# A change to a kernel

A Trainium2 kernel in raw Bass. Each change is traced through the code before it is run; then its result is given, and at the end why.

## The inputs

From the reference program:

~~~python
kernel_name = 'mk_seq_preln_d1_jaxref_r4_92ee07'
_drawn_inputs = setup_inputs
def setup_inputs(seed: int=0):
    np.random.seed(seed)
    _w = jnp.asarray
    def _L0_attn_setup():
        import jax, jax.numpy as jnp
        import numpy as np
        B, L, IN_DIM = (4, 512, 256)
        H, D = (16, 64)
        OUT_DIM = 256
        key = jax.random.key(seed)
        k1, k2, k3 = jax.random.split(key, 3)
        inputs = jax.random.normal(k1, (B, L, IN_DIM), dtype=jnp.float32)
        W_qkv = jax.random.normal(k2, (IN_DIM, 3 * H * D), dtype=jnp.float32) * IN_DIM ** (-0.5)
        W_out = jax.random.normal(k3, (H * D, OUT_DIM), dtype=jnp.float32) * (H * D) ** (-0.5)
        return {'inputs': inputs, 'W_qkv': W_qkv, 'W_out': W_out}
    _L0_attn_in = _L0_attn_setup()
    def _L0_ffn_setup():
        import jax, jax.numpy as jnp
        import numpy as np
        ALPHA = 1.0
        key = jax.random.key(seed)
        ks = jax.random.split(key, 7)
        B, S, IN, OUT = (8, 2048, 256, 256)
        RANK, DDIM, UDIM = (4, 100, 50)
        return {'hidden_states': jax.random.normal(ks[0], (B, S, IN), dtype=jnp.float32), 'W': jax.random.normal(ks[1], (OUT, IN), dtype=jnp.float32) * 0.02, 'b': jax.random.normal(ks[2], (OUT,), dtype=jnp.float32) * 0.02, 'lora_down': jax.random.normal(ks[3], (RANK, DDIM), dtype=jnp.float32) * 0.1, 'lora_up': jax.random.normal(ks[4], (UDIM, RANK), dtype=jnp.float32) * 0.1, 'down_aux': jax.random.normal(ks[5], (DDIM, IN), dtype=jnp.float32) * 0.03, 'up_aux': jax.random.normal(ks[6], (OUT, UDIM), dtype=jnp.float32) * 0.03}
    _L0_ffn_in = _L0_ffn_setup()
    _d = {'L0_attn_inputs': _L0_attn_in['inputs'], 'L0_attn_W_qkv': _L0_attn_in['W_qkv'], 'L0_attn_W_out': _L0_attn_in['W_out'], 'L0_ffn_W': _L0_ffn_in['W'], 'L0_ffn_b': _L0_ffn_in['b'], 'L0_ffn_lora_down': _L0_ffn_in['lora_down'], 'L0_ffn_lora_up': _L0_ffn_in['lora_up'], 'L0_ffn_down_aux': _L0_ffn_in['down_aux'], 'L0_ffn_up_aux': _L0_ffn_in['up_aux']}
    _x0 = _d['L0_attn_inputs']
    _d['L0_attn_inputs'] = jax.random.normal(jax.random.fold_in(jax.random.key(seed), 1), (2, 2048, 256), dtype=_x0.dtype)
    del _x0
    return _d
def setup_inputs(seed=0):
    import zlib
    import numpy as np
    out = dict(_drawn_inputs(seed))
    spreads = {}
    factors = {'L0_ffn_b': 2.939,
     'L0_ffn_lora_down': 3.004,
     'L0_ffn_lora_up': 3.341,
     'L0_ffn_down_aux': 3.105,
     'L0_ffn_up_aux': 3.089}
    for name, (base, spread) in spreads.items():
        noise = np.random.default_rng([zlib.crc32(name.encode()), seed]).standard_normal(out[name].shape)
        drawn = base * np.exp(spread * noise) if base else spread * noise
        out[name] = jnp.asarray(drawn.astype(out[name].dtype))
    for name, factor in factors.items():
        out[name] = (out[name] * factor).astype(out[name].dtype)
    return out
~~~

## The kernel

This version passes the check below. Parts that the changes do not touch are left out, as marked.

~~~python
from contextlib import ExitStack
import concourse.bass as bass
from concourse import mybir
P = 128
F32 = mybir.dt.float32
F32R = mybir.dt.float32r
BF16 = mybir.dt.bfloat16
ALU = mybir.AluOpType
ACT = mybir.ActivationFunctionType
AX = mybir.AxisListType
HEADS = 16
TILE = 512
NB = TILE // P
EPS = 1e-5
LOWEST = -3.0e38
def halves(ap):
    return ap.bitcast(F32)
# ... lines 18 to 29 left out
def wait_apart(eng, sem, value, other, least):
    value = value if isinstance(value, int) else eng.to_reg(value)
    eng.wait_ge(other, least)
    eng.wait_ge(sem, value)
def project_qkv(nc, x, w_qkv, q_t, k_t, v, consts):
    tokens, cin = x.shape
    C = cin // P
    hd = w_qkv.shape[1] // 3
    tiles = tokens // TILE
    QK = 2 * hd // P
    VH = hd // TILE
# ... lines 41 to 48 left out
    with ctx:
        sb = lambda name, shape, dt=F32: ctx.enter_context(nc.sbuf_tensor("a_" + name, shape, dt))
        sem = lambda name: ctx.enter_context(nc.semaphore("a_" + name))
# ... lines 52 to 65 left out
        turned = ctx.enter_context(nc.psum_tensor("a_turned", [P, C, TILE], F32))
# ... lines 67 to 87 left out
        with nc.Block() as block:
# ... lines 89 to 157 left out
            def empty(eng, e, T, g):
# ... lines 159 to 161 left out
                copy = nc.scalar.copy if e == 0 else nc.vector.tensor_copy
# ... lines 163 to 198 left out
            def _(dve):
# ... lines 200 to 203 left out
                def variances(T, u, loads):
                    dve.wait_ge(x_loaded[u], loads * 16)
                    for n in range(NB):
                        last = nc.vector.bn_stats(stats[u][:, n, :], x_in[u][:, n, :])
                    last.then_inc(stats_done, 1)
                    wait_apart(dve, stats_done, T * LINKS + 1, x_loaded[0], 16)
                    for n in range(NB):
                        last = nc.vector.bn_aggr(mean_var[u][:, n, :], stats[u][:, n, :])
                    last.then_inc(stats_done, 1)
# ... lines 213 to 215 left out
                def normalise(T, u):
# ... lines 217 to 219 left out
                    for n in range(NB):
                        last = nc.vector.tensor_scalar(x_norm[u][:, n, :], x_in[u][:, n, :], mean_var[u][:, n, 0:1],
                                                       rstd[u][:, n:n + 1], ALU.subtract, ALU.mult)
                    last.then_inc(normalised, 1)
                def turn(T, u):
                    dve.wait_ge(xt_hi_ready, T + 1)
                    nc.vector.tensor_tensor(xt_lo[u][:], turned[:], halves(xt_hi[u][:]),
                                            ALU.subtract).then_inc(xt_lo_ready, 1)
                def low_part(p):
                    dve.wait_ge(w_hi_ready, p + 1)
                    nc.vector.tensor_tensor(w_lo[:, :, w_cols(p)], w_raw[:, :, w_cols(p)],
                                            halves(w_hi[:, :, w_cols(p)]), ALU.subtract).then_inc(w_lo_ready, 1)
# ... lines 232 to 252 left out
def spread_chunks(units, chunks, nb, recip_parts, first=3, margin=5):
    def width(t, j):
        return 2 * (TILE - max(0, j - nb * t) * P)
    def cost(k):
        ib, c = chunks[k]
# ... lines 258 to 269 left out
    for s in range(len(units)):
        have += room[s] * scale
        mine = []
# ... lines 273 to 281 left out
def attention(nc, q_t, k_t, v, o_t, w_out, batches, scale, consts):
    hd, tokens = q_t.shape
    L = tokens // batches
    D = hd // HEADS
    assert 2 * D == P and batches == 2
# ... lines 287 to 301 stand in the diff
    DIAG = NB * TI
    LAST_ITEM = 2 * PAIRS - 1
    starts = {NB * t * (t + 1) // 2: t for t in range(TI)}
    def late_tile(n, s, previous):
        t = starts.get(s)
        if t is None or (t == 0 and not previous):
            return []
        return [(n, t - 1)] if t else [(n - 1, TI - 1)]
# ... lines 310 to 328 stand in the diff
        o_raw = [sb(f"o_raw{i}", [P, TILE]) for i in range(2)]
        o_norm = sb("o_norm", [P, TILE])
        recip = sb("recip", [P, TILE])
        part_max = sb("part_max", [P, 2, KB, CMAX])
        neg_max = sb("neg_max", [P, P])
        max_rows = sb("max_rows", [P, P], F32R)
        scores = [ps(f"scores{i}", [P, 2, TILE]) for i in range(2)]
        rowwise = ps("rowwise", [P, 2, TILE])
# ... lines 337 to 350 stand in the diff
        max_turned = sem("max_turned")
        max_rows_ready = sem("max_rows_ready")
# ... lines 353 to 359 stand in the diff
        denom_made = sem("denom_made")
        o_copied = sem("o_copied")
        recip_ready = sem("recip_ready")
# ... lines 363 to 403 stand in the diff
                    sp.dma_start(v_in[b][:], src).then_inc(v_loaded[b], 16)
                def store_o(n, item, t):
                    pair, b = item
                    wait_apart(sp, o_ready, n * TI + t + 1 + 2, o_stored, 1)
# ... lines 408 to 446 stand in the diff
                item(0, 0, True, True, False)
                with sp.Fori(0, PAIRS - 2) as pair:
                    item(pair, 1, True, True)
                    item(pair + 1, 0, True, True)
                item(PAIRS - 2, 1, True, True)
                item(PAIRS - 1, 0, True, False)
                item(PAIRS - 1, 1, False, False)
                store_o(2 * PAIRS - 1, (PAIRS - 1, 1), TI - 1)
                sp.wait_ge(o_stored, 16 * TI * 2 * PAIRS + 1)
# ... lines 456 to 501 stand in the diff
                def pv_unit(n, u, s):
                    t, j = units[s]
                    off = off_of(t, j)
                    if s == 0:
# ... lines 506 to 557 stand in the diff
                with pe.Fori(0, PAIRS - 1) as pair:
                    item(pair, 1, True)
                    item(pair + 1, 0, True)
                item(PAIRS - 1, 1, False)
# ... lines 562 to 576 stand in the diff
                    act.wait_ge(scores_made, n * U + s + 1)
                    act.wait_ge(pv_done, n * U + s + 1)
                    tp, jp = units[s - PR]
                    if s < PR or jp >= NB * tp:
                        before = s + DIAG - NB * TI if s < PR else NB * tp + jp - NB * tp + NB
                        act.wait_ge(dve_added, n * DIAG + before + 1)
# ... lines 583 to 585 left out
                    nc.scalar.activation(probs[s % PR][:, :, off:], scores[s % 2][:, :, off:], ACT.Exp,
                                         scale=scale).then_inc(exp_done, 1)
                def copy_o(n, t):
                    slot = [s for s, (a, _) in enumerate(units) if a == t][-1]
                    act.wait_ge(pv_done, n * U + slot + 1 + PR)
                    act.wait_ge(o_ready, n * TI + t + 1)
                    nc.scalar.copy(o_raw[t % 2][:], o_acc[:]).then_inc(o_copied, 1)
                def item(pair, u, following, previous=True):
                    n = pair * 2 + u
                    for s, (t, j) in enumerate(units):
                        exponentials(n, s)
                        if s == 0 and following:
                            act.wait_ge(scores_made, n * U + 1)
# ... lines 599 to 614 stand in the diff
                    item(pair + 1, 0, True)
                item(PAIRS - 1, 1, False)
# ... lines 617 to 631 stand in the diff
                    dve.wait_ge(max_turned, m + 1)
                    nc.vector.tensor_copy(max_rows[:], rowwise[:, 0, 0:P]).then_inc(max_rows_ready, 1)
                def add_unit(n, s):
# ... lines 635 to 641 stand in the diff
                    if d == 0:
                        adds = sum(NB * q - 1 for q in range(1, t + 1))
                        dve.wait_ge(pool_added, n * POOL_ADDS + adds + 1)
                        nc.vector.tensor_tensor(sum_dve[t % 2][:], sum_pool[:], probs[s % PR][:],
                                                ALU.add).then_inc(dve_added, 1)
                        return
                    dve.wait_ge(dve_added, n * DIAG + NB * t + d + NB)
                    nc.vector.tensor_tensor(sum_dve[t % 2][:, :, off:], sum_dve[t % 2][:, :, off:], probs[s % PR][:, :, off:],
                                            ALU.add).then_inc(dve_added, 1)
                def reciprocals(n, t, part, parts):
                    if part == 0:
                        dve.wait_ge(denom_made, n * TI + t + 1)
                        dve.wait_ge(o_ready, n * TI + t + 2)
                    cols = slice(part * TILE // parts, (part + 1) * TILE // parts)
                    last = nc.vector.reciprocal(recip[:, cols], denom[:, cols])
                    if part == parts - 1:
                        last.then_inc(recip_ready, 1)
                def item(pair, u, following, previous=True):
                    n = pair * 2 + u
# ... lines 661 to 679 stand in the diff
                dve.sem_inc(dve_added, NB)
                dve.sem_inc(recip_ready, 1)
# ... lines 682 to 699 stand in the diff
                with dve.Fori(0, PAIRS - 1) as pair:
                    item(pair, 1, True)
                    item(pair + 1, 0, True)
                item(PAIRS - 1, 1, False)
                reciprocals(LAST_ITEM, TI - 1, 0, 1)
            @block.gpsimd
            def _(pool):
                def normalise(n, t):
                    pool.wait_ge(recip_ready, n * TI + t + 2)
# ... lines 709 to 726 stand in the diff
                                first = probs[(s - 1) % PR][:]
                            else:
                                pool.wait_ge(pool_added, n * POOL_ADDS + adds + 1)
                                first = sum_pool[:]
                            nc.gpsimd.tensor_tensor(sum_pool[:], first, probs[s % PR][:], ALU.add
                                                    ).then_inc(pool_added, 1)
# ... lines 733 to 754 stand in the diff
    rank, udim = up_t.shape
    ddim = down_aux.shape[0]
    tokens, cin = x.shape
    hd = o_t.shape[0]
    KC = hd // P
    C = cin // P
    tiles = tokens // TILE
    ctx = ExitStack()
    with ctx:
        sb = lambda name, shape, dt=F32: ctx.enter_context(nc.sbuf_tensor("c_" + name, shape, dt))
        sem = lambda name: ctx.enter_context(nc.semaphore("c_" + name))
# ... lines 766 to 793 left out
        turned = ctx.enter_context(nc.psum_tensor("c_turned", [P, C, TILE], F32))
        ffn = ctx.enter_context(nc.psum_tensor("c_ffn", [P, NB, cin], F32))
# ... lines 796 to 825 left out
        with nc.Block() as block:
            @block.sync
            def _(sp):
                def load_o(T, u, ks, done):
                    sp.dma_start(o_in[u][:, ks, :], o_t[ks.start * P:ks.stop * P, bass.ds(T * TILE, TILE)].rearrange(
                        "(k p) t -> p k t", p=P)).then_inc(done, 16)
# ... lines 832 to 834 left out
                def store(T, u):
                    wait_apart(sp, out_ready, T + 1 + 2, first_loaded[0], 16)
                    sp.dma_start(out[bass.ds(T * TILE, TILE), :].rearrange("(n p) c -> p n c", p=P), out_sb[u][:]
                                 ).then_inc(stored[u], 16)
                def step(T, u, ahead_o, ahead_x, store_last):
                    if ahead_o:
                        wait_apart(sp, o_lo_ready, T + 1 + PARTS, first_loaded[0], 16)
                        load_o(T + 3, 1 - u, slice(0, KC), o_loaded[1 - u])
                    if ahead_x:
                        wait_apart(sp, x1_ready, T + 1 + 2, first_loaded[0], 16)
# ... lines 845 to 872 left out
            def _(pe):
                def out_project(T, u, blocks):
# ... lines 875 to 877 left out
                    for n in blocks:
                        k = 0
                        for kc in range(KC):
                            for a, b in ((o_hi, wo_hi), (o_lo, wo_hi), (o_hi, wo_lo)):
                                last = nc.tensor.matmul(y[u][:, n, :], a[u][:, kc, n * P:(n + 1) * P], b[:, kc, :],
# ... lines 883 to 893 left out
                def feed_forward(T, u):
# ... lines 895 to 897 left out
                    for n in range(NB):
                        for c in range(C):
                            last = nc.tensor.matmul(ffn[:, n, :], xt[u][:, c, n * P:(n + 1) * P],
# ... lines 901 to 914 left out
                for c in range(C):
                    last = nc.tensor.matmul(l_ps[:, c, :], t_sb[:, c * P:(c + 1) * P], up_aux[:], start=True, stop=True)
# ... lines 917 to 924 left out
            def _(act):
# ... lines 926 to 937 left out
                for p in range(PARTS):
                    ks = slice(p * KC // PARTS, (p + 1) * KC // PARTS)
                    act.wait_ge(first_loaded[p], 16)
                    nc.scalar.copy(o_hi[0][:, ks, :], o_in[0][:, ks, :]).then_inc(o_hi_ready, 1)
# ... lines 942 to 954 left out
            def _(dve):
                LINKS = 2 + ROOT_LINKS
                def low(T, u):
                    dve.wait_ge(o_hi_ready, T + PARTS)
                    nc.vector.tensor_tensor(o_lo[u][:], o_in[u][:], halves(o_hi[u][:]),
                                            ALU.subtract).then_inc(o_lo_ready, 1)
                def norm(T, u, loads):
                    dve.wait_ge(x_loaded[u], loads * 16)
# ... lines 963 to 966 left out
                    for n in range(NB):
                        last = nc.vector.bn_stats(stats[u][:, n, :], x1[u][:, n, :])
                    last.then_inc(chain, 1)
                    wait_apart(dve, chain, T * LINKS + 1, x_loaded[0], 16)
                    for n in range(NB):
                        last = nc.vector.bn_aggr(mean_var[u][:, n, :], stats[u][:, n, :])
                    last.then_inc(chain, 1)
# ... lines 974 to 978 left out
                    for n in range(NB):
                        last = nc.vector.tensor_scalar(x_norm[u][:, n, :], x1[u][:, n, :], mean_var[u][:, n, 0:1],
                                                       rstd[u][:, n:n + 1], ALU.subtract, ALU.mult)
                    last.then_inc(normalised, 1)
# ... lines 983 to 990 left out
                nc.vector.tensor_tensor(wo_lo[:], wo_raw[:], halves(wo_hi[:]), ALU.subtract).then_inc(w_lo_ready, 1)
                for p in range(PARTS):
                    ks = slice(p * KC // PARTS, (p + 1) * KC // PARTS)
                    dve.wait_ge(o_hi_ready, p + 1)
                    nc.vector.tensor_tensor(o_lo[0][:, ks, :], o_in[0][:, ks, :], halves(o_hi[0][:, ks, :]),
                                            ALU.subtract).then_inc(o_lo_ready, 1)
# ... lines 997 to 1016 left out
            def _(pool):
                pool.sem_inc(biased, 2)
                pool.wait_ge(b_loaded, 16)
                with pool.Fori(0, halfway) as i:
                    for u in range(2):
# ... lines 1022 to 1024 left out
                        for n in range(NB):
                            last = nc.gpsimd.tensor_tensor(x1b[u][:, n, :], x1[u][:, n, :], bias_rows[:], ALU.add)
                        last.then_inc(biased, 1)
def prepare(nc, consts):
    ctx = ExitStack()
    with ctx:
        filled = ctx.enter_context(nc.semaphore("p_filled"))
        with nc.Block() as block:
# ... lines 1033 to 1050 stand in the diff
    hd = w_qkv.shape[1] // 3
    rows = x.rearrange("b l c -> (b l) c")
    out_rows = out.rearrange("b l c -> (b l) c")
    q_t = nc.dram_tensor("q_t", [hd, tokens], F32).ap()
    k_t = nc.dram_tensor("k_t", [hd, tokens], F32).ap()
    v = nc.dram_tensor("v", [tokens, hd], F32).ap()
    o_t = nc.dram_tensor("o_t", [hd, tokens], F32).ap()
    with ExitStack() as ctx:
# ... lines 1059 to 1066 stand in the diff
        prepare(nc, consts)
        project_qkv(nc, rows, w_qkv, q_t, k_t, v, consts)
        attention(nc, q_t, k_t, v, o_t, w_out, batches, float(hd // HEADS) ** -0.5, consts)
        project_and_ffn(nc, rows, o_t, bias, (w_t, down_t, up_t, down_aux, up_aux_t), out_rows, consts)
def kernel(L0_attn_inputs, L0_attn_W_qkv, L0_attn_W_out, L0_ffn_W, L0_ffn_b, L0_ffn_lora_down,
# ... lines 1072 to 1088 left out
    for name, value in given.items():
        value = np.ascontiguousarray(value)
# ... lines 1091 to 1097 left out
~~~

## The check

Each version is built for the chip and then run in the instruction-level simulator with its race detector on. The run must end, and the outputs must be finite and agree with the reference within bounds. A version can fail by a data race, a semaphore race, a deadlock, NaN or inf, wrong values, a read of memory that it has not written, or a refusal by the build. The simulator fills memory that was never written with NaN and refuses most reads of bytes that still belong to an earlier tile. The race detector takes semaphore waits and drains, with what follows from them, as order. Queue order serves between TensorE's matmuls and transposes, except in the row-tile case below; on another engine it does not order a compute instruction's write after an earlier compute instruction's read, whatever the distance. It also counts as data races, when nothing orders them, two engines on one PSUM bank and 32-partition quadrant, reads included; two matmuls from different row tiles of one tiling mode into one bank and quadrant; and two Pool instructions in which different Q7 cores both read or both write the same 16 partitions, the cores being counted from each operand's start partition. A wait on an engine's compute instruction covers its earlier compute instructions. Most reads of SBUF or PSUM bytes last written under another tensor's name are refused, padding included.

## Change 1, to the kernel above

~~~diff
--- before.py
+++ after.py
@@ -287,15 +287,16 @@
     PAIRS = HEADS // 2
     TI = L // TILE
     KB = L // P
+    LOADS = 2
+    PIECE = L // LOADS
     units = [(t, j) for t in range(TI) for j in range(NB * (t + 1))]
     U = len(units)
     off_of = lambda t, j: max(0, j - NB * t) * P
     chunks = [(ib, c) for ib in range(KB) for c in range(ib // NB + 1)]
     CH = len(chunks)
     CMAX = KB // NB
-    SPLIT_SLOTS = [(0, 1, 2), (2, 3, 4), (6, 7, 8), (12, 13, 14)]
-    Q_DIFF_SLOTS = [2, 5, 9, 15]
-    K_DIFF_SLOTS = [1, 4, 12, 16]
+    HI_SLOTS = [(0, 1), (8, 9)]
+    LO_SLOTS = [5, 10, 12, 13, 17, 18, 19, 25]
     RECIP_PARTS = 3
     slot_chunks = spread_chunks(units, chunks, NB, RECIP_PARTS)
     LAST_CHUNK_SLOT = max(s for s in range(U) if slot_chunks[s])
@@ -310,19 +311,23 @@
     POOL_ADDS = sum(NB * t - 1 for t in range(1, TI))
     AHEAD = 2
     PR = 4
-    assert U % PR == 0 and U % 2 == 0
+    LOS = 2 * TI
+    assert U % PR == 0 and U % 2 == 0 and LOS == len(LO_SLOTS)
+    head = lambda h: slice(h * D, (h + 1) * D)
+    late_keys = lambda h, side: consts["late_keys"][head(h), side + 1 - h, :]
+    early_queries = lambda h, side: consts["early_queries"][head(h), side + 1 - h, :]
     ctx = ExitStack()
     with ctx:
         sb = lambda name, shape, dt=F32: ctx.enter_context(nc.sbuf_tensor("b_" + name, shape, dt))
         ps = lambda name, shape: ctx.enter_context(nc.psum_tensor("b_" + name, shape, F32))
         sem = lambda name: ctx.enter_context(nc.semaphore("b_" + name))
-        k_hh = [sb(f"k_hh{u}", [P, 2, L], F32R) for u in range(2)]
-        k_l1 = [sb(f"k_l1{u}", [P, 2, L], F32R) for u in range(2)]
-        q_hl = [sb(f"q_hl{u}", [P, 2, L], F32R) for u in range(2)]
-        q_hm = [sb(f"q_hm{u}", [P, 2, L], F32R) for u in range(2)]
+        k_hi = [sb(f"k_hi{u}", [P, L], F32R) for u in range(2)]
+        k_lo = [sb(f"k_lo{u}", [P, L], F32R) for u in range(2)]
+        q_hi = [sb(f"q_hi{u}", [P, L], F32R) for u in range(2)]
+        q_lo = [sb(f"q_lo{u}", [P, L], F32R) for u in range(2)]
+        shift = [sb(f"shift{u}", [P, L], F32R) for u in range(2)]
         v_in = [sb(f"v_in{u}", [P, KB, P]) for u in range(2)]
-        k_raw = [sb(f"k_raw{i}", [P, 2, TILE]) for i in range(2)]
-        q_raw = [sb(f"q_raw{i}", [P, 2, TILE]) for i in range(2)]
+        raw = [sb(f"raw{i}", [P, 2, PIECE]) for i in range(LOADS)]
         probs = [sb(f"probs{i}", [P, 2, TILE]) for i in range(PR)]
         sum_pool = sb("sum_pool", [P, 2, TILE])
         sum_dve = [sb(f"sum_dve{i}", [P, 2, TILE]) for i in range(2)]
@@ -337,14 +342,12 @@
         first_buffers = scores + [rowwise]
         o_acc = ps("o_acc", [P, TILE])
         denom = ps("denom", [P, TILE])
-        raw_loaded = [sem(f"raw_loaded{i}") for i in range(2)]
+        raw_loaded = [sem(f"raw_loaded{i}") for i in range(LOADS)]
         v_loaded = [sem(f"v_loaded{u}") for u in range(2)]
         prepared = sem("prepared")
-        ones_placed = sem("ones_placed")
+        shift_cleared = sem("shift_cleared")
         split_hi = sem("split_hi")
-        split_lo_q = sem("split_lo_q")
-        split_lo_k0 = sem("split_lo_k0")
-        split_lo_k = sem("split_lo_k")
+        split_lo = sem("split_lo")
         chunk_made = sem("chunk_made")
         chunk_reduced = sem("chunk_reduced")
         neg_max_ready = sem("neg_max_ready")
@@ -353,7 +356,6 @@
         max_placed = [sem(f"max_placed{u}") for u in range(2)]
         scores_made = sem("scores_made")
         exp_done = sem("exp_done")
-        masked = sem("masked")
         pv_done = sem("pv_done")
         pool_added = sem("pool_added")
         dve_added = sem("dve_added")
@@ -363,41 +365,14 @@
         o_ready = sem("o_ready")
         o_stored = sem("o_stored")
         wo_loaded = sem("wo_loaded")
-        def lo_counts(m, p):
-            k_part = (split_lo_k0, m + 1) if p == 0 else (split_lo_k, m * (TI - 1) + p)
-            return k_part, (split_lo_q, m * TI + p + 1)
-        def wait_lo(eng, m, p):
-            for which, value in lo_counts(m, p):
-                eng.wait_ge(which, value)
-        def k_diff(eng, vec, done, m, u, p):
-            cols = slice(p * TILE, (p + 1) * TILE)
-            eng.wait_ge(split_hi, m * (3 * TI) + 3 * p + 1)
-            vec.tensor_tensor(k_l1[u][0:D, :, cols], k_raw[p % 2][0:D], halves(k_hh[u][0:D, :, cols]),
-                              ALU.subtract).then_inc(done, 1)
-        def q_diff(eng, m, u, p):
-            cols = slice(p * TILE, (p + 1) * TILE)
-            eng.wait_ge(split_hi, m * (3 * TI) + 3 * p + 3)
-            nc.vector.tensor_tensor(q_hl[u][D:P, :, cols], q_raw[p % 2][D:P], halves(q_hm[u][D:P, :, cols]),
-                                    ALU.subtract).then_inc(split_lo_q, 1)
-        def pieces_of(item, p):
-            pair, b = item
-            cols = slice(b * L + p * TILE, b * L + (p + 1) * TILE)
-            for raw, src in ((k_raw, k_t), (q_raw, q_t)):
-                rows = src[bass.ds(pair * P, P), cols].rearrange("(h d) t -> d h t", h=2)
-                for half in range(2):
-                    yield raw[p % 2][half * D:(half + 1) * D, :, :], rows
         with nc.Block() as block:
             @block.sync
             def _(sp):
-                def wait_split(m, p):
-                    values = [(which, value if isinstance(value, int) else sp.to_reg(value))
-                              for which, value in lo_counts(m, p)]
-                    sp.wait_ge(o_stored, 1)
-                    for which, value in values:
-                        sp.wait_ge(which, value)
                 def load_piece(item, p):
-                    for dst, src in pieces_of(item, p):
-                        sp.dma_start(dst, src).then_inc(raw_loaded[p % 2], 16)
+                    pair, b = item
+                    cols = slice(b * L + p * PIECE, b * L + (p + 1) * PIECE)
+                    for i, src in enumerate((k_t, q_t)):
+                        sp.dma_start(raw[p][:, i, :], src[bass.ds(pair * P, P), cols]).then_inc(raw_loaded[p], 16)
                 def load_v(item):
                     pair, b = item
                     src = v[b * L:(b + 1) * L, bass.ds(pair * P, P)].rearrange("(j p) c -> p j c", p=P)
@@ -408,39 +383,32 @@
                     cols = slice(b * L + t * TILE, b * L + (t + 1) * TILE)
                     sp.dma_start(o_t[bass.ds(pair * P, P), cols], o_norm[:]).then_inc(o_stored, 16)
                 def place_max(m, u):
-                    sp.wait_ge(max_rows_ready, m + 1)
-                    sp.dma_start(halves(q_hm[u][D:D + 1, :, :]).rearrange("o h (b i) -> o (h b) i", i=P),
-                                 halves(max_rows[0:2 * KB, :])).then_inc(max_placed[u], 16)
+                    wait_apart(sp, max_rows_ready, m + 1, shift_cleared, 2)
+                    for h in range(2):
+                        sp.dma_start(halves(shift[u][h * D:h * D + 1, :]).rearrange("o (b i) -> o b i", i=P),
+                                     halves(max_rows[h * KB:(h + 1) * KB, :])).then_inc(max_placed[u], 16)
                 def item(pair, u, following, second, previous=True):
                     n = pair * 2 + u
                     nxt = (pair + u, 1 - u)
                     if following:
-                        for p in range(2, TI):
-                            wait_split(n + 1, p - 2)
-                            load_piece(nxt, p)
+                        wait_apart(sp, pv_done, n * U + 1 + PR, o_stored, 1)
+                        load_v(nxt)
                     if previous:
                         store_o(n - 1, (pair - 1 + u, 1 - u), TI - 1)
-                    if following:
-                        wait_apart(sp, pv_done, n * U + 1 + PR, o_stored, 1)
-                        load_v(nxt)
                     store_o(n, (pair, u), 0)
-                    store_o(n, (pair, u), 1)
-                    if second:
-                        for p in range(2):
-                            wait_split(n + 1, p + 2)
+                    for p in range(LOADS):
+                        if second:
+                            wait_apart(sp, split_lo, (n + 1) * LOS + (p + 1) * (LOS // LOADS), o_stored, 1)
                             load_piece((pair + 1, u), p)
-                    store_o(n, (pair, u), 2)
+                        store_o(n, (pair, u), p + 1)
                     if following:
                         place_max(n + 1, 1 - u)
                 sp.sem_inc(o_stored, 1)
-                load_piece((0, 0), 0)
-                load_piece((0, 0), 1)
-                for p in range(2, TI):
-                    wait_split(0, p - 2)
+                for p in range(LOADS):
                     load_piece((0, 0), p)
                 load_v((0, 0))
-                for p in range(2):
-                    wait_split(0, p + 2)
+                for p in range(LOADS):
+                    sp.wait_ge(split_lo, (p + 1) * (LOS // LOADS))
                     load_piece((0, 1), p)
                 place_max(0, 0)
                 sp.dma_start(consts["wo_raw"][:], w_out.rearrange("(k p) n -> p k n", p=P)).then_inc(wo_loaded, 16)
@@ -456,46 +424,56 @@
                 sp.wait_ge(wo_loaded, 16)
             @block.tensor
             def _(pe):
-                def score_unit(n, u, s, between=lambda: None):
+                def score_unit(n, u, s):
                     t, j = units[s]
                     if s == 0:
-                        pe.wait_ge(max_placed[u], (n - u) * 8 + 16)
+                        pe.wait_ge(split_lo, n * LOS + LOS)
+                        pe.wait_ge(max_placed[u], (n - u) * 16 + 32)
                     pe.wait_ge(exp_done, n * U + s + 1)
-                    lo = t * TILE + off_of(t, j)
-                    lo = min(lo, (t + 1) * TILE - 2 * P)
-                    hi = (t + 1) * TILE
-                    for h in range(2):
-                        out = scores[s % 2][:, h, lo - t * TILE:TILE]
-                        keys = slice(j * P, (j + 1) * P)
-                        nc.tensor.matmul(out, k_hh[u][:, h, keys], q_hl[u][:, h, lo:hi], start=True, stop=False)
-                        last = nc.tensor.matmul(out, k_l1[u][0:D + 1, h, keys], q_hm[u][0:D + 1, h, lo:hi],
-                                                start=False, stop=True)
-                        if h == 0:
-                            between()
+                    off = off_of(t, j)
+                    lo = min(off, TILE - 2 * P)
+                    queries = slice(t * TILE + lo, (t + 1) * TILE)
+                    keys = slice(j * P, (j + 1) * P)
+                    diagonal = j >= NB * t
+                    for term, (a, b) in enumerate(((k_hi, q_hi), (k_hi, q_lo), (k_lo, q_hi), (None, shift))):
+                        for h in range(2):
+                            lhs = consts["first_row"][head(h), :] if a is None else a[u][head(h), keys]
+                            last = nc.tensor.matmul(scores[s % 2][:, h, lo:TILE], lhs, b[u][head(h), queries],
+                                                    start=(term == 0), stop=(term == 3 and not diagonal))
+                    if diagonal:
+                        for side in range(2):
+                            cols = slice(off + side * D, off + (side + 1) * D)
+                            for h in range(2):
+                                last = nc.tensor.matmul(scores[s % 2][:, h, cols], late_keys(h, side),
+                                                        consts["pick"][head(h), :], start=False, stop=(side == 1))
                     last.then_inc(scores_made, 1)
-                def chunk_waits(m, k, h):
-                    ib, c = chunks[k]
-                    if c == 0 and ib % NB == 0 and h == 0:
-                        wait_lo(pe, m, ib // NB)
-                    if k == 0 and h == 0:
-                        pe.wait_ge(max_rows_ready, m)
-                    if k > 0:
-                        pe.wait_ge(chunk_reduced, m * 2 * CH + 2 * k + h - 1)
-                def chunk(m, u, k, h):
-                    chunk_waits(m, k, h)
-                    chunk_products(u, k, h, rowwise)
-                def chunk_products(u, k, h, rowwise):
+                def chunk_products(u, k, rowwise):
                     ib, c = chunks[k]
                     width = min(TILE, (ib + 1) * P - c * TILE)
                     wide = max(width, 2 * P)
                     diagonal = c == ib // NB
-                    last = nc.tensor.matmul(rowwise[:, h, 0:wide], q_hl[u][:, h, ib * P:(ib + 1) * P],
-                                            k_hh[u][:, h, c * TILE:c * TILE + wide],
-                                            start=True, stop=not diagonal)
+                    for h in range(2):
+                        last = nc.tensor.matmul(rowwise[:, h, 0:wide], q_hi[u][head(h), ib * P:(ib + 1) * P],
+                                                k_hi[u][head(h), c * TILE:c * TILE + wide],
+                                                start=True, stop=not diagonal)
                     if diagonal:
-                        last = nc.tensor.matmul(rowwise[:, h, width - P:width], consts["ident_bf"][:],
-                                                consts["above"][:], start=False, stop=True)
+                        for side in range(2):
+                            cols = slice(width - P + side * D, width - P + (side + 1) * D)
+                            for h in range(2):
+                                last = nc.tensor.matmul(rowwise[:, h, cols], early_queries(h, side),
+                                                        consts["pick"][head(h), :], start=False, stop=(side == 1))
                     last.then_inc(chunk_made, 1)
+                def first_of_piece(k):
+                    ib, c = chunks[k]
+                    return ib * P // PIECE + 1 if c == 0 and ib * P % PIECE == 0 else None
+                def chunk(m, u, k):
+                    if first_of_piece(k):
+                        pe.wait_ge(split_hi, m * 2 * LOADS + 2 * first_of_piece(k))
+                    if k == 0:
+                        pe.wait_ge(max_rows_ready, m)
+                    else:
+                        pe.wait_ge(chunk_reduced, m * CH + k)
+                    chunk_products(u, k, rowwise)
                 def turn_max(m):
                     pe.wait_ge(neg_max_ready, m + 1)
                     nc.tensor.transpose(rowwise[:, 0, 0:P], neg_max[:], consts["ident"][:]).then_inc(max_turned, 1)
@@ -506,52 +484,41 @@
                         pe.wait_ge(v_loaded[u], (n - u) * 8 + 16)
                     if j == 0:
                         pe.wait_ge(o_copied, n * TI + t + 1)
-                    if j >= NB * t:
-                        pe.wait_ge(masked, n * DIAG + NB * t + (j - NB * t) + 1)
-                    else:
-                        pe.wait_ge(exp_done, n * U + s + 1 + 2)
+                    pe.wait_ge(exp_done, n * U + s + 1 + 2)
                     for h in range(2):
-                        last = nc.tensor.matmul(o_acc[h * D:(h + 1) * D, off:], v_in[u][:, j, h * D:(h + 1) * D],
+                        last = nc.tensor.matmul(o_acc[head(h), off:], v_in[u][:, j, head(h)],
                                                 probs[s % PR][:, h, off:], start=(j == 0), stop=(j == NB * t + NB - 1))
                     last.then_inc(pv_done, 1)
                 def denominators(n, t):
                     pe.wait_ge(dve_added, n * DIAG + NB * (t + 1) + NB)
                     pe.wait_ge(recip_ready, n * TI + t + 1)
                     for h in range(2):
-                        last = nc.tensor.matmul(denom[h * D:(h + 1) * D, :], consts["ones"][:, 0:D],
+                        last = nc.tensor.matmul(denom[head(h), :], consts["ones"][:, 0:D],
                                                 sum_dve[t % 2][:, h, :], start=True, stop=True)
                     last.then_inc(denom_made, 1)
                 def item(pair, u, following, previous=True):
                     n = pair * 2 + u
                     for s, (t, j) in enumerate(units):
-                        mine = [(k, h) for k in slot_chunks[s] for h in range(2)] if following else []
-                        def one_chunk():
-                            if mine:
-                                k, h = mine.pop(0)
-                                chunk(n + 1, 1 - u, k, h)
                         if s + AHEAD < U:
-                            score_unit(n, u, s + AHEAD, one_chunk)
+                            score_unit(n, u, s + AHEAD)
                         elif following:
                             score_unit(n + 1, 1 - u, s + AHEAD - U)
-                        one_chunk()
+                        if following:
+                            for k in slot_chunks[s]:
+                                chunk(n + 1, 1 - u, k)
                         pv_unit(n, u, s)
                         if following and s == LAST_CHUNK_SLOT + 1:
                             turn_max(n + 1)
-                        while mine:
-                            one_chunk()
                         for late in late_tile(n, s - 1, previous):
                             denominators(*late)
                 pe.sem_inc(pv_done, PR)
                 for k in range(CH):
-                    ib, c = chunks[k]
-                    if c == 0 and ib % NB == 0:
-                        wait_lo(pe, 0, ib // NB)
+                    if first_of_piece(k):
+                        pe.wait_ge(split_hi, 2 * first_of_piece(k))
                     if k >= 3:
-                        pe.wait_ge(chunk_reduced, 2 * (k - 2))
-                    for h in range(2):
-                        chunk_products(0, k, h, first_buffers[k % 3])
+                        pe.wait_ge(chunk_reduced, k - 2)
+                    chunk_products(0, k, first_buffers[k % 3])
                 turn_max(0)
-                pe.wait_ge(ones_placed, 2)
                 for s in range(AHEAD):
                     score_unit(0, 0, s)
                 item(0, 0, True, False)
@@ -562,15 +529,13 @@
                 denominators(LAST_ITEM, TI - 1)
             @block.scalar
             def _(act):
-                def split_copy(m, u, p, which, loads):
-                    cols = slice(p * TILE, (p + 1) * TILE)
+                def split_copy(u, p, which, loads):
+                    cols = slice(p * PIECE, (p + 1) * PIECE)
                     if which == 0:
-                        act.wait_ge(raw_loaded[p % 2], loads)
-                        nc.scalar.copy(k_hh[u][:, :, cols], k_raw[p % 2][:]).then_inc(split_hi, 1)
-                    elif which == 1:
-                        nc.scalar.copy(q_hm[u][:, :, cols], q_raw[p % 2][:]).then_inc(split_hi, 1)
+                        act.wait_ge(raw_loaded[p], loads)
+                        nc.scalar.copy(k_hi[u][:, cols], raw[p][:, 0, :]).then_inc(split_hi, 1)
                     else:
-                        nc.scalar.copy(q_hl[u][0:D, :, cols], q_raw[p % 2][0:D]).then_inc(split_hi, 1)
+                        nc.scalar.copy(q_hi[u][:, cols], raw[p][:, 1, :]).then_inc(split_hi, 1)
                 def exponentials(n, s):
                     t, j = units[s]
                     off = off_of(t, j)
@@ -599,16 +564,15 @@
                         for late in late_tile(n, s, previous):
                             copy_o(*late)
                         if following:
-                            for p in range(TI):
-                                for which in range(3):
-                                    if SPLIT_SLOTS[p][which] == s:
-                                        loads = ((n + 1) * (TI // 2) + p // 2 + 1) * 64
-                                        split_copy(n + 1, 1 - u, p, which, loads)
+                            for p in range(LOADS):
+                                for which in range(2):
+                                    if HI_SLOTS[p][which] == s:
+                                        split_copy(1 - u, p, which, (n + 2) * 32)
                 act.sem_inc(exp_done, 2)
                 act.sem_inc(o_copied, 1)
-                for p in range(TI):
-                    for which in range(3):
-                        split_copy(0, 0, p, which, (p // 2 + 1) * 64)
+                for p in range(LOADS):
+                    for which in range(2):
+                        split_copy(0, p, which, 32)
                 item(0, 0, True, False)
                 with act.Fori(0, PAIRS - 1) as pair:
                     item(pair, 1, True)
@@ -617,15 +581,23 @@
                 copy_o(LAST_ITEM, TI - 1)
             @block.vector
             def _(dve):
-                def reduce_chunk(m, k):
+                def split_diff(m, u, i):
+                    part, which = divmod(i, 2)
+                    p, half = divmod(part, TI // LOADS)
+                    cols = slice(part * TILE, (part + 1) * TILE)
+                    inner = slice(half * TILE, (half + 1) * TILE)
+                    lo, hi = (q_lo, q_hi) if which else (k_lo, k_hi)
+                    dve.wait_ge(split_hi, m * 2 * LOADS + 2 * p + which + 1)
+                    nc.vector.tensor_tensor(lo[u][:, cols], raw[p][:, which, inner], halves(hi[u][:, cols]),
+                                            ALU.subtract).then_inc(split_lo, 1)
+                def reduce_chunk(m, k, rowwise):
                     ib, c = chunks[k]
                     width = min(TILE, (ib + 1) * P - c * TILE)
-                    for h in range(2):
-                        dve.wait_ge(chunk_made, m * 2 * CH + 2 * k + h + 1)
-                        nc.vector.tensor_reduce(part_max[:, h, ib, c:c + 1], rowwise[:, h, 0:width], AX.X,
-                                                ALU.max).then_inc(chunk_reduced, 1)
+                    dve.wait_ge(chunk_made, m * CH + k + 1)
+                    nc.vector.tensor_reduce(part_max[:, :, ib, c], rowwise[:, :, 0:width], AX.X,
+                                            ALU.max).then_inc(chunk_reduced, 1)
                 def finish_max(m):
-                    dve.wait_ge(chunk_reduced, (m + 1) * 2 * CH)
+                    dve.wait_ge(chunk_reduced, (m + 1) * CH)
                     nc.vector.tensor_reduce(neg_max[:, 0:2 * KB].rearrange("p (h b) -> p h b", h=2), part_max[:],
                                             AX.X, ALU.max, negate=True).then_inc(neg_max_ready, 1)
                 def take_rows(m):
@@ -635,7 +607,7 @@
                     t, j = units[s]
                     d = j - NB * t
                     off = d * P
-                    dve.wait_ge(masked, n * DIAG + NB * t + d + 1)
+                    dve.wait_ge(exp_done, n * U + s + 1 + 2)
                     if d == 0 and t == 0:
                         nc.vector.tensor_copy(sum_dve[t % 2][:], probs[s % PR][:]).then_inc(dve_added, 1)
                         return
@@ -661,19 +633,15 @@
                     for s, (t, j) in enumerate(units):
                         if following:
                             for k in slot_chunks[s]:
-                                reduce_chunk(n + 1, k)
+                                reduce_chunk(n + 1, k, rowwise)
                             if s == LAST_CHUNK_SLOT:
                                 finish_max(n + 1)
                             if s == LAST_CHUNK_SLOT + 1:
                                 take_rows(n + 1)
                         if j >= NB * t:
                             add_unit(n, s)
-                        if following:
-                            if K_DIFF_SLOTS[0] == s:
-                                k_diff(dve, nc.vector, split_lo_k0, n + 1, 1 - u, 0)
-                            for p in range(TI):
-                                if Q_DIFF_SLOTS[p] == s:
-                                    q_diff(dve, n + 1, 1 - u, p)
+                        if following and s in LO_SLOTS:
+                            split_diff(n + 1, 1 - u, LO_SLOTS.index(s))
                         for part in range(RECIP_PARTS):
                             for late in late_tile(n, s - 2 - part, previous):
                                 reciprocals(*late, part, RECIP_PARTS)
@@ -682,18 +650,17 @@
                 nc.vector.memset(part_max[:], LOWEST).then_inc(prepared, 1)
                 nc.vector.memset(neg_max[:], 0.0).then_inc(prepared, 1)
                 dve.wait_ge(prepared, 2)
-                k_diff(dve, nc.vector, split_lo_k0, 0, 0, 0)
-                q_diff(dve, 0, 0, 0)
-                for p in range(TI):
-                    mine = [k for k in range(CH) if chunks[k][0] // NB == p]
-                    for k in mine:
-                        if p + 1 < TI and k == mine[len(mine) // 2]:
-                            q_diff(dve, 0, 0, p + 1)
-                        ib, c = chunks[k]
-                        width = min(TILE, (ib + 1) * P - c * TILE)
-                        dve.wait_ge(chunk_made, 2 * k + 2)
-                        nc.vector.tensor_reduce(part_max[:, :, ib, c], first_buffers[k % 3][:, :, 0:width], AX.X,
-                                                ALU.max).then_inc(chunk_reduced, 2)
+                per_piece = LOS // LOADS
+                for p in range(LOADS):
+                    mine = [k for k in range(CH) if chunks[k][0] * P // PIECE == p]
+                    for at, k in enumerate(mine):
+                        if at % 4 == 1 and at // 4 < per_piece:
+                            split_diff(0, 0, p * per_piece + at // 4)
+                        if k >= CH:
+                            continue
+                        reduce_chunk(0, k, first_buffers[k % 3])
+                    for i in range((len(mine) + 2) // 4, per_piece):
+                        split_diff(0, 0, p * per_piece + i)
                 finish_max(0)
                 take_rows(0)
                 item(0, 0, True, False)
@@ -709,18 +676,11 @@
                     pool.wait_ge(o_copied, n * TI + t + 2)
                     pool.wait_ge(o_stored, (n * TI + t) * 16 + 1)
                     nc.gpsimd.tensor_tensor(o_norm[:], o_raw[t % 2][:], recip[:], ALU.mult).then_inc(o_ready, 1)
-                def item(pair, u, following, previous=True):
+                def item(pair, u, previous=True):
                     n = pair * 2 + u
                     adds = 0
                     for s, (t, j) in enumerate(units):
-                        if j >= NB * t:
-                            off = off_of(t, j)
-                            wait_apart(pool, exp_done, n * U + s + 1 + 2, exp_done, 2)
-                            block_ = probs[s % PR][:, :, off:off + P]
-                            nc.gpsimd.affine_select(out=block_, in_=block_, compare_op=ALU.is_ge, fill=0.0, base=0,
-                                                    pattern=[[0, 2], [1, P]], channel_multiplier=-1
-                                                    ).then_inc(masked, 1)
-                        elif j >= 1:
+                        if 1 <= j < NB * t:
                             pool.wait_ge(exp_done, n * U + s + 1 + 2)
                             if j == 1:
                                 pool.wait_ge(dve_added, n * DIAG + NB * (t - 1) + 1 + NB)
@@ -733,22 +693,15 @@
                             adds += 1
                         for late in late_tile(n, s - 2 - RECIP_PARTS, previous):
                             normalise(*late)
-                        if following:
-                            for p in range(1, TI):
-                                if K_DIFF_SLOTS[p] == s:
-                                    k_diff(pool, nc.gpsimd, split_lo_k, n + 1, 1 - u, p)
                 pool.sem_inc(pool_added, 1)
                 pool.sem_inc(o_ready, 2)
                 for u in range(2):
-                    nc.gpsimd.memset(halves(k_l1[u][D:D + 1]), 1.0).then_inc(ones_placed, 1)
-                pool.wait_ge(ones_placed, 2)
-                for p in range(1, TI):
-                    k_diff(pool, nc.gpsimd, split_lo_k, 0, 0, p)
-                item(0, 0, True, False)
+                    nc.gpsimd.memset(halves(shift[u][:]), 0.0).then_inc(shift_cleared, 1)
+                item(0, 0, False)
                 with pool.Fori(0, PAIRS - 1) as pair:
-                    item(pair, 1, True)
-                    item(pair + 1, 0, True)
-                item(PAIRS - 1, 1, False)
+                    item(pair, 1)
+                    item(pair + 1, 0)
+                item(PAIRS - 1, 1)
                 normalise(LAST_ITEM, TI - 1)
 def project_and_ffn(nc, x, o_t, bias, ffn_weights, out, consts):
     w_t, down_t, up_t, down_aux, up_aux_t = ffn_weights
@@ -1033,18 +986,33 @@
             @block.gpsimd
             def _(pool):
                 nc.gpsimd.memset(consts["ident"][:], 0.0).then_inc(filled, 1)
-                nc.gpsimd.memset(consts["ident_bf"][:], 0.0).then_inc(filled, 1)
-                nc.gpsimd.memset(consts["above"][:], 0.0).then_inc(filled, 1)
+                nc.gpsimd.memset(consts["pick"][:], 0.0).then_inc(filled, 1)
+                nc.gpsimd.memset(consts["late_keys"][:], 0.0).then_inc(filled, 1)
+                nc.gpsimd.memset(consts["early_queries"][:], 0.0).then_inc(filled, 1)
                 nc.gpsimd.memset(consts["ones"][:], 1.0).then_inc(filled, 1)
-                pool.wait_ge(filled, 4)
-                for name in ("ident", "ident_bf"):
-                    nc.gpsimd.affine_select(out=consts[name][:], in_=consts[name][:], compare_op=ALU.not_equal,
-                                            fill=1.0, base=0, pattern=[[-1, P]], channel_multiplier=1
+                nc.gpsimd.memset(halves(consts["first_row"][:]), 0.0).then_inc(filled, 1)
+                pool.wait_ge(filled, 6)
+                nc.gpsimd.affine_select(out=consts["ident"][:], in_=consts["ident"][:], compare_op=ALU.not_equal,
+                                        fill=1.0, base=0, pattern=[[-1, P]], channel_multiplier=1
+                                        ).then_inc(filled, 1)
+                H = P // 2
+                for h in range(2):
+                    nc.gpsimd.affine_select(out=consts["pick"][:], in_=consts["pick"][:], compare_op=ALU.not_equal,
+                                            fill=1.0, base=-h * H, pattern=[[-1, H]], channel_multiplier=1
                                             ).then_inc(filled, 1)
-                nc.gpsimd.affine_select(out=consts["above"][:], in_=consts["above"][:], compare_op=ALU.is_ge,
-                                        fill=LOWEST, base=0, pattern=[[-1, P]], channel_multiplier=1
-                                        ).then_inc(filled, 1)
-                pool.wait_ge(filled, 7)
+                    pool.wait_ge(filled, 8 + h)
+                for i in range(3):
+                    late = consts["late_keys"][:, i, :]
+                    nc.gpsimd.affine_select(out=late, in_=late, compare_op=ALU.is_ge, fill=LOWEST, base=(i - 1) * H,
+                                            pattern=[[-1, P]], channel_multiplier=1).then_inc(filled, 1)
+                    early = consts["early_queries"][:, i, :]
+                    nc.gpsimd.affine_select(out=early, in_=early, compare_op=ALU.is_ge, fill=LOWEST,
+                                            base=-(i - 1) * H, pattern=[[1, P]], channel_multiplier=-1
+                                            ).then_inc(filled, 1)
+                pool.wait_ge(filled, 15)
+                for h in range(2):
+                    nc.gpsimd.memset(halves(consts["first_row"][h * H:h * H + 1, :]), 1.0).then_inc(filled, 1)
+                pool.wait_ge(filled, 17)
 def build(nc, x, w_qkv, w_out, w_t, bias, down_t, up_t, down_aux, up_aux_t, out):
     batches, length, cin = x.shape
     tokens = batches * length
@@ -1059,8 +1027,10 @@
         sb = lambda name, shape, dt=F32: ctx.enter_context(nc.sbuf_tensor("p_" + name, shape, dt))
         consts = {
             "ident": sb("ident", [P, P]),
-            "ident_bf": sb("ident_bf", [P, P], BF16),
-            "above": sb("above", [P, P], BF16),
+            "pick": sb("pick", [P, P // 2], BF16),
+            "late_keys": sb("late_keys", [P, 3, P], BF16),
+            "early_queries": sb("early_queries", [P, 3, P], BF16),
+            "first_row": sb("first_row", [P, P], F32R),
             "ones": sb("ones", [P, P]),
             "wo_raw": sb("wo_raw", [P, hd // P, cin]),
         }
~~~

### Trace

1. The diff, in order.
- Constants: LOADS=2, PIECE=1024, HI_SLOTS, LO_SLOTS replace the old split slots; LOS=8.
- SBUF: k_hi/k_lo/q_hi/q_lo/shift `[P, L]` in pairs, and two raw `[P,2,1024]`.
- Semaphores: shift_cleared and split_lo are new; masked, ones_placed and three split counters go.
- SP: loads by piece, load_v before the store, place_max in two DMAs.
- PE: scores in four 64-row terms plus a bf16 mask; chunks do both heads per increment.
- ACT: four copies per item. DVE: eight differences; one reduce per chunk. Pool: masking and differences leave; shift is cleared.
- prepare: pick, late_keys, early_queries, first_row.

2. prepare's counts. Six memsets give 6, and the wait is 6. ident gives 7, pick h=0 gives 8 (wait 8), pick h=1 gives 9 (wait 9), six selects give 15 (wait 15), two memsets give 17. The memset of `first_row[64:65]` counts its Q7 cores from partition 64 while the full clear used another core there; `pool.wait_ge(filled, 15)` lies between. Every constant is fully written first. Growth is 2176−512 bytes per partition, while attention shrinks by 48 KiB.

3. Are the masks right? late_keys keeps where (i−1)·64 + p − y ≥ 0. With i = side+1−h and p = 64h+r this is side·64 + r − y ≥ 0. pick on head(h) is a 64×64 identity, so the output at key y and query side·64+r is LOWEST exactly for later keys. early_queries gives y − side·64 − r ≥ 0 with y the query, which suits rowwise. Indices run over 0, 1, 2. LOWEST times 0 is 0, one LOWEST is added per element, −3e38 fits bf16, and exp gives 0. With off=384, lo=256: columns 256:384 are unmasked, but exp reads only from off.

4. Do row tiles collide in a bank? scores and rowwise are two banks, one per h. Every 64-row matmul uses `head(h)` on both operands and writes bank h, including shift and masks. Row tile 0 stays in bank 0 and row tile 64 in bank 1. The transpose uses 128 rows and waits for neg_max_ready. As the Trainium skill's PSUM page says, first_mm clears the whole bank by quadrant; only term 0 starts, and the two heads' open groups are in separate banks. Closed.

5. Score terms: hi·hi, hi·lo, lo·hi and first_row·shift. first_row has ones on partitions 0 and 64; shift has maxima there and memset zeros elsewhere, so nothing unwritten is multiplied. place_max writes max_rows rows h·16..h·16+15 to partition 64h, which matches the (h b) order of neg_max. The maximum now uses hi·hi only; it is a common shift of a softmax row and cancels.

6. place_max order. `wait_apart(sp, max_rows_ready, m + 1, shift_cleared, 2)` puts both clears before the DMA. Item m's row replaces m−2's: turn_max(m) is queued on PE after item m−2's scores, then DVE, then SP. Two DMAs add 32. PE waits (n−u)·16+32: n=0 gives 32, n=2 gives 64, n=3 (u=1) gives 64, n=15 gives 256. Full totals only, as the DMA page of the Trainium skill requires. max_rows is rewritten only after a PE turn that follows this wait.

7. raw. Each piece is two DMAs, 32. ACT waits 32 for item 0 and (n+2)·32 for item n+1; item 1 waits 64, item 15 waits 512. Reload for item n+2 waits split_lo (n+1)·8+4(p+1). Indices 0..3 of split_diff read piece 0 and 4..7 piece 1, so n=0 waits 12 and 16, after item 1's pieces. ACT's reads are covered because split_diff waits split_hi m·4+2p+which+1. Last reload: n=13, item 15.

8. k_hi and friends: can ACT overwrite operands still in use? In item n it writes buffers of item n−1 after `act.wait_ge(scores_made, n * U + 1)`, when every score of n−1 is complete. DVE's lo writes follow split_hi. The new `pe.wait_ge(split_lo, n * LOS + LOS)` covers hi and lo before the scores.

9. Prologue on DVE. mine has 12 chunks for piece 0 and 28 for piece 1. Positions 1, 5, 9 issue differences 0, 1, 2; the tail range(3,4) issues 3; piece 1 issues 4..7 at 1, 5, 9, 13; range(7,4) is empty. Eight in all, in order. PE's k≥3 waits k−2, freeing the buffer of k−3. chunk_reduced ends at 40, matching finish_max(0).

10. Steady chunks. chunk_made m·40+k+1 against chunk_reduced m·40+k: one each. k=0 waits max_rows_ready m, after DVE's last rowwise read and after finish_max read part_max. The reduce takes `[P,2,width]` to `[P,2]`, the form the old prologue used.

11. Could piece 1 come too late for its chunk? k=12 (ib=8) needs split_hi +4, from ACT slot 9. exp(9) needs score 9, issued by PE in slot 7, and pv 5. spread_chunks gets the same arguments as before, and the old code needed pool's slot-12 difference for that chunk. Pool reached it past exp(11), whose score PE issues in slot 9, so k=12 lies at slot 9 or later. No cycle there. k=0 needs ACT slot 1, with first=3.

12. What went with masked? PV, DVE adds now wait exp_done n·U+s+3, with the preset 2: exactly exp(s). Pool no longer writes probs, so that write needs no order. ACT's reuse waits pv_done and dve_added: s=0 needs real n·16−3, the t=3 d=0 add of slot 36. Lines 583 to 585 are left out; they are unchanged, and pool's off-diagonal reads are too.

13. SP order. load_v needs pv unit 0 of item n, which depends on copy_o(n−1,3), not on its store; copy_o needs normalise (n−1,1) only. store t=0 comes at pool slot 9, then split_lo at DVE slot 13, store 1 at pool slot 17, split_lo at DVE slot 25, store 2 at pool slot 29, then place_max, before PE slot 38 needs it. Each wait points backward. The last item has neither following nor second and still stores t=1 and t=2.

14. Forecast: no fault stands. The riskiest access is the 64-row-tile matmul pairs; `scores[s % 2][:, h, lo:TILE]` with `b[u][head(h), queries]` keeps each row tile in its own bank. The residual doubt is builder rules for float32r at row 64, on which the Trainium skill does not say. A pass is expected.

Verdict before the run: it passes the check (chance of passing: 83 in 100).

### Result

The version passed the check. It also gave the right result on a Trainium2 chip.

## Why change 1 passed

A near version failed with a data race:

~~~text
RaceCondition: Serialization hazard (Pool instruction with Q7 core 4 writing SBUF partitions 64-79 then Pool instruction with Q7 core 0 writing SBUF partitions 64-79): the earlier instruction is Pool instruction #20 and engine Pool is only synchronized with Pool instructions through #14 when the current instruction issues; two Q7 cores both reading, or both writing, the same 16 SBUF partitions at the same time can corrupt data and hang the Pool engine (seen on trn2 hardware). Make the Pool engine wait for the earlier instruction's completion before it issues the current one.
Earlier instruction:
[cut]
~~~

From that version to this one:

~~~diff
--- before.py
+++ after.py
@@ -1010,4 +1010,5 @@
                                             base=-(i - 1) * H, pattern=[[1, P]], channel_multiplier=-1
                                             ).then_inc(filled, 1)
+                pool.wait_ge(filled, 15)
                 for h in range(2):
                     nc.gpsimd.memset(halves(consts["first_row"][h * H:h * H + 1, :]), 1.0).then_inc(filled, 1)
~~~

The place that could most easily break is the end of `prepare` on the Pool queue. Before `first_row` gets its ones, six `affine_select` instructions write `late_keys` and `early_queries` over all 128 partitions. Counted from start partition 0, core 4 serves partitions 64-79. The `h=1` memset, `first_row[h * H:h * H + 1, :]`, starts at partition 64, so core 0 serves 64-79.

The deciding rule comes from the message: two Q7 cores writing the same 16 partitions need a completion wait between them, even on different tensors. The GPSIMD page agrees that consecutive Pool instructions are no barrier between cores.

`pool.wait_ge(filled, 15)` supplies that wait: 6 memsets, `ident`, two `pick` selects and six later selects make 15. The near version lacks only that line. Its last wait was for 9, the second `pick` select.

The message fits: synchronized through #14, earlier instruction #20, six apart. So #20 is likely the last `early_queries` select and the later one the `h=1` memset; the message does not name them. The `h=0` memset uses core 0 on partitions 0-15, as the selects do, so it makes no such conflict.

The trace in hindsight. The forecast was right. Step 2 decided it: it saw the shifted core count for `first_row[64:65]` and quoted the wait for 15. Its partner, "the full clear used another core there", is true but was already covered by the wait for 6; the six selects, which the near version leaves open, were not named as partners. Step 11 leaned on `spread_chunks`, partly left out, by way of the old kernel's waits. The pass settles step 14's doubt on float32r operands at row 64 for this build, and the chip run gave the right result.

To carry over. When a Pool instruction starting at a nonzero partition is added after full-height Pool instructions, count the Q7 cores from each operand's start and check for a completion wait covering every earlier one on those partitions, including those on other tensors.
